# Kept-row selection as one accumulated count tile with a single matmul, and the ternary FFN weights transposed by DMA instead of on the tensor engine

A Trainium2 kernel in Tile, reviewed for correctness before it was run.

## The reference

~~~python
import numpy as np
import jax
import jax.numpy as jnp
def _softmax(x, axis=-1):
    return jax.nn.softmax(x, axis=axis)
def _gelu(x):
    return jax.nn.gelu(x, approximate=True)
def _silu(x):
    return jax.nn.silu(x)
def _sigmoid(x):
    return jax.nn.sigmoid(x)
def _layernorm(x, axis=-1, eps=1e-05):
    m = jnp.mean(x, axis=axis, keepdims=True)
    v = jnp.var(x, axis=axis, keepdims=True)
    return (x - m) / jnp.sqrt(v + eps)
def _scatter_add(tgt, idx, src, axis=0):
    return tgt.at[idx].add(src)
def _segment_sum(src, seg, n):
    return jax.ops.segment_sum(src, seg, n)
kernel_name = 'mk_flamingo_gated_d1_seqx_r2_6b4097'
def setup_inputs(seed: int=0):
    np.random.seed(seed)
    _w = jnp.asarray
    def _rec_inputs():
        import jax
        import jax.numpy as jnp
        _rk = jax.random.key(seed)
        x = 7.22e-05 + 1 * jax.random.normal(jax.random.fold_in(_rk, 1), (16, 224, 512), jnp.float32)
        _lenS = 224 - jax.random.randint(jax.random.fold_in(_rk, 7), (16,), 0, max(1, 224 // 4) + 1, jnp.int32)
        _lenS2 = 750 - jax.random.randint(jax.random.fold_in(_rk, 8), (16,), 0, max(1, 750 // 4) + 1, jnp.int32)
        _ctx_768P = jax.random.normal(jax.random.fold_in(_rk, 11), (16, 16, 384), jnp.float32)
        _ctx_768c = jax.random.dirichlet(jax.random.fold_in(_rk, 511), 0.3 * jnp.ones((16,), jnp.float32), (16, 750))
        _ctx_768t = jnp.einsum('bsk,bkd->bsd', _ctx_768c, _ctx_768P)
        _ctx_768t = _ctx_768t * jax.lax.rsqrt(jnp.mean(jnp.square(_ctx_768t)) + 1e-12) * 0.953939
        ctx_768 = -0.000191848 + 0.999787 * (_ctx_768t + 0.3 * jax.random.normal(jax.random.fold_in(_rk, 611), (16, 750, 384), jnp.float32))
        _validS = jnp.arange(224)[None, :] < _lenS[:, None]
        _validS2 = jnp.arange(750)[None, :] < _lenS2[:, None]
        _causal = jnp.tril(jnp.ones((224, 224), dtype=bool))
        mask_BxS2_bk0 = jnp.logical_not(jnp.broadcast_to(_validS2[:, :], (16, 750)))
        _g = jax.random.normal(jax.random.fold_in(_rk, 9001), (2, 1), jnp.float32)
        _g = jnp.sign(_g) * jnp.maximum(jnp.abs(_g), 1.0) + (_g == 0) * 1.0
        g_xattn = _g[0]
        g_ffn = _g[1]
        return (x, ctx_768, mask_BxS2_bk0, g_xattn, g_ffn)
    x, ctx_768, mask_BxS2_bk0, g_xattn, g_ffn = _rec_inputs()
    def _L0_xattn_setup():
        import jax, jax.numpy as jnp
        import numpy as np
        HEADS = 8
        DIM_HEAD = 64
        QUERY_DIM = 512
        CONTEXT_DIM = 384
        INNER = HEADS * DIM_HEAD
        key = jax.random.key(seed)
        ks = jax.random.split(key, 8)
        b, n, j = (4, 1024, 1024)
        x = jax.random.normal(ks[0], (b, n, QUERY_DIM), dtype=jnp.float32)
        context = jax.random.normal(ks[1], (b, j, CONTEXT_DIM), dtype=jnp.float32)
        mask = jax.random.randint(ks[2], (b, j), 0, 2).astype(jnp.bool_)
        W_q = jax.random.normal(ks[3], (QUERY_DIM, INNER), dtype=jnp.float32) / np.sqrt(QUERY_DIM)
        W_k = jax.random.normal(ks[4], (CONTEXT_DIM, INNER), dtype=jnp.float32) / np.sqrt(CONTEXT_DIM)
        W_v = jax.random.normal(ks[5], (CONTEXT_DIM, INNER), dtype=jnp.float32) / np.sqrt(CONTEXT_DIM)
        W_o = jax.random.normal(ks[6], (INNER, QUERY_DIM), dtype=jnp.float32) / np.sqrt(INNER)
        b_o = jax.random.normal(ks[7], (QUERY_DIM,), dtype=jnp.float32) * 0.01
        return {'x': x, 'context': context, 'mask': mask, 'W_q': W_q, 'W_k': W_k, 'W_v': W_v, 'W_o': W_o, 'b_o': b_o}
    _L0_xattn_all = _L0_xattn_setup()
    _L0_xattn_in = {k: v for k, v in _L0_xattn_all.items() if k in ('W_q', 'W_k', 'W_v', 'W_o', 'b_o')}
    del _L0_xattn_all
    def _L0_ffn_setup():
        import jax, jax.numpy as jnp
        import numpy as np
        EPS = 1e-05
        def rmsnorm(x):
            return x * jax.lax.rsqrt(jnp.mean(x * x, axis=-1, keepdims=True) + EPS)
        def act_quant(x):
            scale = 127.0 / jnp.clip(jnp.max(jnp.abs(x), axis=-1, keepdims=True), 1e-05)
            q = jnp.clip(jnp.round(x * scale), -128.0, 127.0) / scale
            return x + jax.lax.stop_gradient(q - x)
        def weight_quant(w):
            scale = 1.0 / jnp.clip(jnp.mean(jnp.abs(w)), 1e-05)
            q = jnp.clip(jnp.round(w * scale), -1.0, 1.0) / scale
            return w + jax.lax.stop_gradient(q - w)
        def bitlinear(x, w, b):
            xq = act_quant(rmsnorm(x))
            wq = weight_quant(w)
            return jnp.einsum('bsd,fd->bsf', xq, wq) + b
        key = jax.random.key(seed)
        k0, k1, k2 = jax.random.split(key, 3)
        B, S, D, F = (2, 4096, 512, 2048)
        x = jax.random.normal(k0, (B, S, D), dtype=jnp.float32)
        w1 = jax.random.normal(k1, (F, D), dtype=jnp.float32) * (1.0 / np.sqrt(D))
        b1 = jnp.zeros((F,), dtype=jnp.float32)
        w2 = jax.random.normal(k2, (D, F), dtype=jnp.float32) * (1.0 / np.sqrt(F))
        b2 = jnp.zeros((D,), dtype=jnp.float32)
        return {'x': x, 'w1': w1, 'b1': b1, 'w2': w2, 'b2': b2}
    _L0_ffn_all = _L0_ffn_setup()
    _L0_ffn_in = {k: v for k, v in _L0_ffn_all.items() if k in ('w1', 'b1', 'w2', 'b2')}
    del _L0_ffn_all
    return {'x': x, 'ctx_768': ctx_768, 'mask_BxS2_bk0': mask_BxS2_bk0, 'g_xattn': g_xattn, 'g_ffn': g_ffn, 'L0_xattn_W_q': _L0_xattn_in['W_q'], 'L0_xattn_W_k': _L0_xattn_in['W_k'], 'L0_xattn_W_v': _L0_xattn_in['W_v'], 'L0_xattn_W_o': _L0_xattn_in['W_o'], 'L0_xattn_b_o': _L0_xattn_in['b_o'], 'L0_ffn_w1': _L0_ffn_in['w1'], 'L0_ffn_b1': _L0_ffn_in['b1'], 'L0_ffn_w2': _L0_ffn_in['w2'], 'L0_ffn_b2': _L0_ffn_in['b2']}
def reference(x, ctx_768, mask_BxS2_bk0, g_xattn, g_ffn, L0_xattn_W_q, L0_xattn_W_k, L0_xattn_W_v, L0_xattn_W_o, L0_xattn_b_o, L0_ffn_w1, L0_ffn_b1, L0_ffn_w2, L0_ffn_b2):
    import jax
    import jax.numpy as jnp
    def _L0_xattn_ref(x, context, mask, W_q, W_k, W_v, W_o, b_o):
        import jax, jax.numpy as jnp
        import numpy as np
        HEADS = 8
        DIM_HEAD = 64
        QUERY_DIM = 512
        CONTEXT_DIM = 384
        INNER = HEADS * DIM_HEAD
        b, n, _ = x.shape
        j = context.shape[1]
        scale = DIM_HEAD ** (-0.5)
        q = (x @ W_q).reshape(b, n, HEADS, DIM_HEAD)
        k = (context @ W_k).reshape(b, j, HEADS, DIM_HEAD)
        v = (context @ W_v).reshape(b, j, HEADS, DIM_HEAD)
        sim = jnp.einsum('bihd,bjhd->bhij', q, k) * scale
        max_neg = -jnp.finfo(sim.dtype).max
        sim = jnp.where(mask[:, None, None, :], sim, max_neg)
        attn = jax.nn.softmax(sim, axis=-1)
        out = jnp.einsum('bhij,bjhd->bihd', attn, v).reshape(b, n, INNER)
        return out @ W_o + b_o
    def _L0_ffn_ref(x, w1, b1, w2, b2):
        import jax, jax.numpy as jnp
        import numpy as np
        EPS = 1e-05
        def rmsnorm(x):
            return x * jax.lax.rsqrt(jnp.mean(x * x, axis=-1, keepdims=True) + EPS)
        def act_quant(x):
            scale = 127.0 / jnp.clip(jnp.max(jnp.abs(x), axis=-1, keepdims=True), 1e-05)
            q = jnp.clip(jnp.round(x * scale), -128.0, 127.0) / scale
            return x + jax.lax.stop_gradient(q - x)
        def weight_quant(w):
            scale = 1.0 / jnp.clip(jnp.mean(jnp.abs(w)), 1e-05)
            q = jnp.clip(jnp.round(w * scale), -1.0, 1.0) / scale
            return w + jax.lax.stop_gradient(q - w)
        def bitlinear(x, w, b):
            xq = act_quant(rmsnorm(x))
            wq = weight_quant(w)
            return jnp.einsum('bsd,fd->bsf', xq, wq) + b
        h = bitlinear(x, w1, b1)
        h = jax.nn.gelu(h, approximate=False)
        return bitlinear(h, w2, b2)
    x = x + jnp.tanh(g_xattn[0]) * _L0_xattn_ref(_layernorm(x, axis=-1), ctx_768, mask_BxS2_bk0, L0_xattn_W_q, L0_xattn_W_k, L0_xattn_W_v, L0_xattn_W_o, L0_xattn_b_o)
    x = x + jnp.tanh(g_ffn[0]) * _L0_ffn_ref(_layernorm(x, axis=-1), L0_ffn_w1, L0_ffn_b1, L0_ffn_w2, L0_ffn_b2)
    return x
_drawn_inputs = setup_inputs
def setup_inputs(seed=0):
    import zlib
    import numpy as np
    out = dict(_drawn_inputs(seed))
    spreads = {'L0_ffn_b1': (0.0, 0.1), 'L0_ffn_b2': (0.0, 0.1)}
    factors = {'L0_xattn_b_o': 4.294}
    for name, (base, spread) in spreads.items():
        noise = np.random.default_rng([zlib.crc32(name.encode()), seed]).standard_normal(out[name].shape)
        drawn = base * np.exp(spread * noise) if base else spread * noise
        out[name] = jnp.asarray(drawn.astype(out[name].dtype))
    for name, factor in factors.items():
        out[name] = (out[name] * factor).astype(out[name].dtype)
    return out
~~~

## The kernel before

This version passed the check below.

Parts that the change does not touch are left out, as marked.

~~~python
from contextlib import ExitStack
import concourse.bass as bass
import concourse.tile as tile
from concourse import mybir
from concourse.masks import make_identity
from concourse._compat import with_exitstack
F32 = mybir.dt.float32
BF16 = mybir.dt.bfloat16
AF = mybir.ActivationFunctionType
ALU = mybir.AluOpType
AX = mybir.AxisListType
HEADS = 8
DH = 64
EPS = 1e-5
FMAX = 3.4028234663852886e38
RND = 12582912.0
GROUP = 4
CAPS = (192,) * 8 + (128,) * 8
F8 = mybir.dt.float8e4
def order_batches(ctx, tc, sh, mask, x, context):
    nc = tc.nc
    P = 128
    B, J = mask.shape
    S = x.shape[1]
    NJ = 6
    TJ = J // NJ
    const = sh.const
    sel = ctx.enter_context(tc.tile_pool(name="sel", bufs=1))
    ps = ctx.enter_context(tc.tile_pool(name="ps_sel", bufs=1, space=bass.MemoryType.PSUM))
    m8 = sel.tile([B, J], mask.dtype, name="m8")
    nc.sync.dma_start(m8, mask)
    m = sel.tile([B, J], BF16, name="m")
# ... lines 33 to 36 left out
    number = sel.tile([B, 1], F32, name="number")
    numbers(number, [[0, 1]], 0, 1)
    across = sel.tile([B, B], F32, name="across")
    numbers(across, [[1, B]], 0, 0)
    number_of = sel.tile([B, P], F32, name="number_of")
    numbers(number_of, [[0, P]], 0, 1)
    spread_no = sel.tile([P, 4, 8], F32, name="spread_no")
    start = sel.tile([P, B], F32, name="start")
    numbers(start, [[-S, B]], 0, 0)
    at = sel.tile([P, 4, 8], F32, name="at_token")
    numbers(at, [[7 * P, 4], [P, 8]], 0, 1)
    def spread(dst, src, first, second):
        by4 = src.rearrange("p (g s) -> p g s", s=4)
        first.tensor_copy(
# ... lines 51 to 56 left out
    sh.place = const.tile([P, 192], BF16, name="place")
    sh.place_f = const.tile([P, 320], BF16, name="place_f")
    spread(spread_no, start, nc.gpsimd, nc.gpsimd)
    nc.gpsimd.tensor_tensor(at, at, spread_no, ALU.add)
    tri = sel.tile([TJ, TJ], BF16, name="tri")
# ... lines 62 to 65 left out
    sh.one = one = const.tile([TJ, TJ], BF16, name="one")
    nc.gpsimd.memset(one, 1.0)
    cap = sel.tile([1, B], F32, name="cap")
    nc.gpsimd.memset(cap[:, :8], CAPS[0] + 0.5)
    nc.gpsimd.memset(cap[:, 8:], CAPS[8] + 0.5)
    kept = sel.tile([B, 1], F32, name="kept_of")
# ... lines 72 to 76 left out
    key = sel.tile([B, 1], F32, name="key")
    nc.vector.scalar_tensor_tensor(key, kept, float(B), number, ALU.mult, ALU.add)
    diag = sel.tile([B, B], F32, name="diag")
    nc.vector.tensor_scalar(diag, sh.ident[:B, :B], key, None, ALU.mult)
    pk = ps.tile([B, B], F32, name="pk")
    nc.tensor.matmul(pk, lhsT=sh.ones[:B, :B], rhs=diag, start=True, stop=True)
    above = sel.tile([B, B], F32, name="above")
    nc.vector.tensor_scalar(above, pk, key, None, ALU.is_gt)
    rank = sel.tile([B, 1], F32, name="rank")
    nc.vector.tensor_reduce(rank, above, AX.X, ALU.add)
    perm = sel.tile([B, B], F32, name="perm")
    nc.vector.tensor_scalar(perm, across, rank, None, ALU.is_equal)
    kept_bc = sel.tile([B, P], F32, name="kept_bc")
    nc.vector.tensor_scalar(kept_bc, sh.ones[:B, :], kept, None, ALU.mult)
    perm16 = sel.tile([B, B], BF16, name="perm16")
    nc.gpsimd.tensor_copy(perm16, perm)
    po = ps.tile([P, 2, B], F32, name="po")
    nc.tensor.matmul(po[:, 0, :], lhsT=kept_bc, rhs=perm, start=True, stop=True)
    nc.tensor.matmul(po[:, 1, :], lhsT=number_of, rhs=perm, start=True, stop=True)
    pm = ps.tile([P, NJ, B], F32, name="pm")
    for n in range(NJ):
        nc.tensor.matmul(pm[:TJ, n, :], lhsT=m[:, n * TJ : (n + 1) * TJ], rhs=perm16, start=True, stop=True)
    mT = sel.tile([TJ, NJ, B], BF16, name="mT")
    nc.scalar.copy(mT, pm[:TJ])
    pc = ps.tile([P, NJ, B], F32, name="pc")
# ... lines 102 to 104 left out
    sh.upto = const.tile([TJ, NJ, B], F32, name="upto")
    nc.scalar.copy(sh.upto, pc[:TJ])
    sh.slots = const.tile([P, 2, B], F32, name="slots")
    nc.vector.tensor_copy(sh.slots, po)
    odd = sel.tile([1, 2, B], F32, name="odd")
    nc.vector.tensor_tensor(odd[:, 0, :], sh.slots[0:1, 0, :], cap, ALU.is_gt)
    nc.vector.tensor_scalar(odd[:, 1, :], sh.slots[0:1, 0, :], 0.5, None, ALU.is_lt)
    odds = sel.tile([1, 1], F32, name="odds")
    nc.vector.tensor_reduce(odds, odd, AX.XY, ALU.add)
    n_odd = const.tile([1, 1], mybir.dt.int32, name="n_odd")
    nc.vector.tensor_copy(n_odd, odds)
    sh.first = const.tile([P, B], F32, name="first")
    nc.scalar.activation(sh.first, sh.slots[:, 1, :], AF.Copy, scale=float(J))
    where = sel.tile([P, 4, 8], F32, name="where")
    spread(where, sh.slots[:, 1, :], nc.vector, nc.gpsimd)
    sh.token = const.tile([P, 4, 8], mybir.dt.int32, name="token")
# ... lines 121 to 150 left out
):
    nc = tc.nc
    P = 128
    D = x.shape[2]
    C = context.shape[2]
    FF = w1.shape[0]
    ND, NC, NF = D // P, C // P, FF // P
    sh = Shared()
    sh.FF, sh.D = FF, D
    sh.const = const = ctx.enter_context(tc.tile_pool(name="const", bufs=1))
    sh.w1_dram, sh.w2_dram = w1, w2
    sh.ident = const.tile([P, P], F32, name="ident")
    sh.ident16 = const.tile([P, P], BF16, name="ident16")
    sh.ones = const.tile([P, P], F32, name="ones")
    sh.mhalf = const.tile([P, 2], F32, name="mhalf")
    sh.wk = const.tile([P, NC, D], F32, name="wk_sb")
    sh.wv = const.tile([P, NC, D], F32, name="wv_sb")
    sh.wq = const.tile([P, ND, D], F32, name="wq_sb")
    sh.wo = const.tile([P, ND, D], F32, name="wo_sb")
    sh.w1T = const.tile([P, ND, FF], F8, name="w1T")
    sh.w2T = const.tile([P, NF, D], F8, name="w2T")
    sh.bo = const.tile([P, D], F32, name="bo_bc")
    sh.b1 = const.tile([P, FF], F32, name="b1_bc")
    sh.b2 = const.tile([P, D], F32, name="b2_bc")
    sh.tgates = const.tile([P, 2], F32, name="tgates")
    gates = const.tile([P, 2], F32, name="gates")
# ... lines 177 to 207 left out
def ternary_weights(tc, sh, gen, evict):
    nc = tc.nc
    P = 128
    FF, D = sh.FF, sh.D
    w1, w2, w1T, w2T, ones, ident16, const = sh.w1_dram, sh.w2_dram, sh.w1T, sh.w2T, sh.ones, sh.ident16, sh.const
    inv_sw = []
    with tc.tile_pool(name="prep", bufs=2) as prep:
        NPC = 4
        W = FF * D // P // NPC
        for wi, wsrc in enumerate((w1, w2)):
            raws = []
            sums = const.tile([P, NPC], F32, name=f"wsums_{wi}")
            for k in range(NPC):
                raw = prep.tile([P, W], F32, tag="raw", name=f"raw_{wi}_{k}", bufs=6)
# ... lines 222 to 230 left out
            tot = const.tile([P, 1], F32, name=f"wtot_{wi}")
# ... lines 232 to 234 left out
            mean = const.tile([P, 1], F32, name=f"wmean_{wi}")
            nc.vector.tensor_scalar(mean, pt, 1.0 / (FF * D), 1e-5, ALU.mult, ALU.max)
            sw = const.tile([P, 1], F32, name=f"sw_{wi}")
            nc.vector.reciprocal(sw, mean)
            isw = const.tile([P, 1], F32, name=f"isw_{wi}")
            nc.vector.reciprocal(isw, sw)
            inv_sw.append(isw)
            for k in range(NPC):
# ... lines 243 to 245 left out
                wq16 = prep.tile([P, W], BF16, tag="wq16", name=f"wq16_{wi}_{k}")
# ... lines 247 to 266 left out
def dense_path(ctx, tc, sh, x, context, mask, out):
    nc = tc.nc
    P = 128
    B, S, D = x.shape
    _, J, C = context.shape
    FF = sh.FF
    NQ = 2
    TQ = S // NQ
    NJ = 6
    TJ = J // NJ
    JH = J // 2
    ND = D // P
    NC = C // P
    NF = FF // P
    NP = HEADS // 2
    NB = 512
# ... lines 283 to 286 left out
    pa = ctx.enter_context(tc.tile_pool(name="pa", bufs=1))
    ps_sim = ctx.enter_context(tc.tile_pool(name="ps_sim", bufs=2, space=bass.MemoryType.PSUM))
    ps_gen = ctx.enter_context(tc.tile_pool(name="ps_gen", bufs=3, space=bass.MemoryType.PSUM))
    ps_av = ctx.enter_context(tc.tile_pool(name="ps_av", bufs=1, space=bass.MemoryType.PSUM))
    turn = [0]
    def evict(dst, src):
        turn[0] += 1
        kind = {"saturate": False} if dst.dtype == F8 else {}
# ... lines 295 to 298 left out
    def gen(shape, dtype, name):
        return ps_gen.tile(shape, dtype, tag="gen", name=name)
    def load_context(b):
        ctx_sb = pa.tile([TJ, NJ, C], F32, tag="ctx", name=f"ctx_{b}")
# ... lines 303 to 306 left out
    def steps_context(b, ctx_sb=None):
        st = live.setdefault(b, {})
        def load():
            st["ctx"] = ctx_sb if ctx_sb is not None else load_context(b)
            st["ctxT"] = pa.tile([P, NC, J], F32, tag="ctxT", name=f"ctxT_{b}")
            st["kT"] = pa.tile([P, NP, J], F32, tag="kv", name=f"kT_{b}", bufs=3)
# ... lines 313 to 336 left out
    def values(b):
        st = live[b]
        v_sb = pa.tile([TJ, NJ, D], F32, tag="kv", name=f"v_{b}", bufs=3)
# ... lines 340 to 355 left out
    pb = ctx.enter_context(tc.tile_pool(name="pb", bufs=1))
    def small(name, n=1):
        return pb.tile([TQ, n], F32, tag=f"s{n}", name=name, bufs=24 if n == 1 else 4)
    def rsqrt_into(dst, src, scale):
        nc.gpsimd.tensor_scalar(dst, src, scale, EPS, ALU.mult, ALU.add)
        nc.gpsimd.tensor_tensor(dst, dst, mhalf[:TQ, 0:1], ALU.pow)
    def layernorm(dst, src, name):
        stats = small(f"bs_{name}", 6)
        nc.vector.bn_stats(stats, src)
# ... lines 365 to 369 left out
    def row(name):
        return pb.tile([TQ, D], F32, tag="row", name=name, bufs=4)
    def steps_query(b):
        st = live.setdefault(b, {})
        def load():
            st["y"] = []
            for q in range(NQ):
                y = pb.tile([TQ, D], F32, tag="y", name=f"y_{b}_{q}", bufs=2 * GROUP + 2)
                nc.sync.dma_start(y, x[b, q * TQ : (q + 1) * TQ, :])
                st["y"].append(y)
            mb = pb.tile([TQ, J], F32, tag="mask", name=f"mask_{b}", bufs=2)
# ... lines 381 to 383 left out
            st["qT"] = pb.tile([P, NP, S], F32, tag="qT", name=f"qT_{b}", bufs=2)
# ... lines 385 to 389 left out
        def trans(q):
            if q == 0:
                st["xnT"] = pb.tile([P, ND, S], F32, tag="xnT", name=f"xnT_{b}", bufs=1)
# ... lines 393 to 414 left out
    def scores(b, q, p):
        st = live[b]
        sims = [
            ps_sim.tile([TQ, 2, NB], F32, tag="sim", name=f"sim_{b}_{q}_{p}_{j}") for j in range(2)
# ... lines 419 to 428 left out
        if p == 0:
            st["sum", q] = pb.tile([TQ, HEADS], F32, tag="sum", name=f"sum_{b}_{q}", bufs=3)
        probs = []
        for j in range(2):
            pr = pb.tile([TQ, J], F32, tag="p", name=f"p_{b}_{q}_{p}_{j}", bufs=4)
# ... lines 434 to 450 left out
    def weighted(b, q, p, probs):
        st = live[b]
        pT = []
        for g in range(3):
# ... lines 455 to 460 left out
            t = pb.tile([TJ, 4, TQ], F32, tag="pT", name=f"pT_{b}_{q}_{p}_{g}", bufs=4)
            evict(t, pt)
            pT.append(t)
        if p == 0:
            st["av", q] = ps_av.tile([TQ, D], F32, tag="av", name=f"av_{b}_{q}")
# ... lines 466 to 476 left out
        if p == NP - 1:
            rec = pb.tile([TQ, HEADS], F32, tag="sum", name=f"rec_{b}_{q}", bufs=3)
# ... lines 479 to 487 left out
    def project(b, q):
# ... lines 489 to 494 left out
        xoT = pb.tile([P, ND, TQ], F32, tag="pT", name=f"xoT_{b}_{q}", bufs=4)
# ... lines 496 to 505 left out
    def quant_scales(src, ss, junk, n, isw, name):
# ... lines 507 to 514 left out
        nc.vector.reciprocal(sa, m)
        nc.vector.tensor_scalar(sa, sa, 127.0, None, ALU.mult)
        c = small(f"c_{name}")
        nc.vector.reciprocal(c, sa)
        nc.vector.tensor_scalar(c, c, isw[:TQ], None, ALU.mult)
        return r, sa, c
    def ffn_norm(b, q):
# ... lines 522 to 525 left out
        xq = pb.tile([TQ, D], BF16, tag="xq", name=f"xq_{nm}", bufs=2)
# ... lines 527 to 531 left out
    def ffn_up(b, q, f):
        nm = f"{b}_{q}"
        pt = gen([P, ND, TQ], BF16, f"xqp_{nm}")
        for d in range(ND):
            nc.tensor.transpose(pt[:, d, :], f["xq"][:, d * P : (d + 1) * P], ident16[:TQ, :TQ])
        xqT = pb.tile([P, ND, TQ], BF16, tag="xqT", name=f"xqT_{nm}", bufs=2)
        evict(xqT, pt)
        h = pa.tile([TQ, FF], F32, tag="kv", name=f"h_{nm}", bufs=3)
        for g in range(FF // (2 * NB)):
            ph = ps_sim.tile([TQ, 2, NB], F32, tag="sim", name=f"hp_{nm}_{g}")
            for i in range(2):
                at = (2 * g + i) * NB
                for d in range(ND):
                    nc.tensor.matmul(
                        ph[:, i, :],
                        lhsT=xqT[:, d, :],
                        rhs=w1T[:, d, at : at + NB],
                        start=(d == 0),
                        stop=(d == ND - 1),
# ... lines 551 to 556 left out
        hq = pb.tile([TQ, FF], BF16, tag="hq", name=f"hq_{nm}", bufs=2)
# ... lines 558 to 562 left out
    def ffn_down(b, q, f):
        nm = f"{b}_{q}"
        hqT = pb.tile([P, NF, TQ], BF16, tag="hqT", name=f"hqT_{nm}", bufs=1)
        for g in range(NF // 8):
            pt = gen([P, 8, TQ], BF16, f"hqp_{nm}_{g}")
            for i in range(8):
                at = (8 * g + i) * P
                nc.tensor.transpose(pt[:, i, :], f["hq"][:, at : at + P], ident16[:TQ, :TQ])
            evict(hqT[:, 8 * g : 8 * g + 8, :], pt)
        po = gen([TQ, D], F32, f"fp_{nm}")
        for k in range(NF):
            nc.tensor.matmul(
                po, lhsT=hqT[:, k, :], rhs=w2T[:, k, :], start=(k == 0), stop=(k == NF - 1)
            )
        o = row(f"fo_{nm}")
        nc.vector.scalar_tensor_tensor(o, po, f["c2"], b2_bc, ALU.mult, ALU.add)
        nc.vector.scalar_tensor_tensor(o, o, tgates[:, 1:2], live[b]["y"][q], ALU.mult, ALU.add)
        nc.sync.dma_start(out[b, q * TQ : (q + 1) * TQ, :], o)
    for step in steps_query(0):
        step()
    NU = NQ * NP
    for g0 in range(0, B, GROUP):
# ... lines 585 to 587 left out
        todo = []
        late = []
        for i, (b, q, p) in enumerate(units):
            if q == 0 and p == 0:
# ... lines 592 to 598 left out
            todo = todo[n:]
            after = scores(*units[i + 1]) if i + 1 < len(units) else None
            while late:
                project(*late.pop())
            weighted(b, q, p, probs)
            if p == NP - 1:
                late.append((b, q))
            probs = after
        while late:
            project(*late.pop())
        tiles = [(b, q) for b in batches for q in range(NQ)]
        f = {0: ffn_norm(*tiles[0])}
# ... lines 611 to 619 left out
def compact_path(ctx, tc, sh, x, context, out, late_loads):
    nc = tc.nc
    P = 128
    B, S, D = x.shape
    _, J, C = context.shape
    FF = sh.FF
    NQ = 2
    TQ = S // NQ
    NJ = 6
    TJ = J // NJ
    ND = D // P
    NC = C // P
    NF = FF // P
    NP = HEADS // 2
    NB = 512
    NTOK = B * S // P
    RING = 4 * S
    I32 = mybir.dt.int32
    I16 = mybir.dt.int16
    ident, ident16 = sh.ident, sh.ident16
    w1T, w2T = sh.w1T, sh.w2T
    pa = ctx.enter_context(tc.tile_pool(name="pa", bufs=1))
    ps_sim = ctx.enter_context(tc.tile_pool(name="ps_sim", bufs=2, space=bass.MemoryType.PSUM))
    ps_gen = ctx.enter_context(tc.tile_pool(name="ps_gen", bufs=4, space=bass.MemoryType.PSUM))
    load = {"v": 0.0, "s": 0.0}
    latest = {}
    def evict(dst, src, cols):
        kind = {"saturate": False} if dst.dtype == F8 else {}
        v, s = 80 + 1.2 * cols, 90 + 1.0 * cols
        if load["v"] + v <= load["s"] + s:
            load["v"] += v
            latest["v"] = nc.vector.tensor_copy(dst, src, **kind).ins
        else:
            load["s"] += s
            latest["s"] = nc.scalar.copy(dst, src, **kind).ins
    def gen(shape, dtype, name):
        return ps_gen.tile(shape, dtype, tag="gen", name=name)
    def wide(shape, dtype, name):
        return ps_sim.tile(shape, dtype, tag="sim", name=name)
    def numbers(tile, pattern, base, step):
        nc.gpsimd.iota(
            tile, pattern=pattern, base=base, channel_multiplier=step, allow_small_or_imprecise_dtypes=True
        )
    def pow_half(dst):
        nc.gpsimd.tensor_tensor(dst, dst, sh.mhalf[:, : dst.shape[1]], ALU.pow)
    last = []
    def small(name, n=2):
        if last:
            return pa.tile([P, n], F32, tag=f"last{n}", name=name, bufs=24 if n == 2 else 6)
        return pa.tile([P, n], F32, tag=f"s{n}", name=name, bufs=24 if n == 2 else 6)
# ... lines 670 to 672 left out
    out_rows = out.rearrange("b s d -> (b s) d")
    def fetch_x(dst, t):
        nc.gpsimd.indirect_dma_start(
            out=dst,
            out_offset=None,
            in_=x_rows,
            in_offset=bass.IndirectOffsetOnAxis(ap=token(t), axis=0),
            bounds_check=B * S - 1,
            oob_is_err=False,
        )
    live = [{} for _ in range(B + 1)]
    kctx = context.rearrange("b j c -> (b j) c")
    def rows_of(s, t):
        return min(CAPS[s] - t * P, P)
    def select(s):
        st = live[s]
        cap = CAPS[s]
        nt = 2 if cap > P else 1
        ind = pa.tile([TJ, NJ, 192], BF16, tag="ind", name=f"ind_{s}", bufs=1)
        for n in range(NJ):
            nc.vector.tensor_scalar(ind[:, n, :cap], sh.place[:TJ, :cap], sh.upto[:, n, s : s + 1], None, ALU.is_ge)
        load["v"] += 6 * 170
        pi = gen([P, 2], F32, f"pi_{s}")
        for t in range(nt):
            rows = rows_of(s, t)
            for n in range(NJ):
                nc.tensor.matmul(
                    pi[:rows, t : t + 1],
                    lhsT=ind[:, n, t * P : t * P + rows],
                    rhs=sh.one[:, 0:1],
                    start=(n == 0),
                    stop=(n == NJ - 1),
                )
        keys = pa.tile([P, 2], I32, tag="keys", name=f"keys_{s}", bufs=3)
        for t in range(nt):
            rows = rows_of(s, t)
            nc.vector.tensor_scalar(
                keys[:rows, t : t + 1],
                pi[:rows, t : t + 1],
                float(J - 1),
                sh.first[:rows, s : s + 1],
                ALU.min,
                ALU.add,
            )
        st["keys"] = keys
        mb = pa.tile([TQ, 320], F32, tag="mask", name=f"mask_{s}", bufs=1)
        nm = 320 if nt > 1 else P
        nc.vector.tensor_scalar(
            mb[:, :nm], sh.place_f[:TQ, :nm], sh.slots[:TQ, 0, s : s + 1], -FMAX, ALU.is_ge, ALU.mult
        )
        st["mask"] = mb
    def gather(s):
        st = live[s]
        nt = 2 if CAPS[s] > P else 1
        kept = pa.tile([P, 2, C], F32, tag="ctx", name=f"ctx_{s}", bufs=2)
        for t in range(nt):
            rows = rows_of(s, t)
            nc.gpsimd.indirect_dma_start(
                out=kept[:rows, t, :],
                out_offset=None,
                in_=kctx,
                in_offset=bass.IndirectOffsetOnAxis(ap=st["keys"][:rows, t : t + 1], axis=0),
                bounds_check=B * J - 1,
                oob_is_err=False,
            )
        st["ctx"] = kept
    def context_pieces(s):
        st = live[s]
        cap = CAPS[s]
        nt = 2 if cap > P else 1
        def trans(c0, c1):
            if c0 == 0:
                st["ctxT"] = pa.tile([P, NC, 192], F32, tag="ctxT", name=f"ctxT_{s}", bufs=1)
                st["kT"] = pa.tile([P, NP, 320], F32, tag="kT", name=f"kT_{s}", bufs=2)
                st["v"] = pa.tile([P, D], F32, tag="v", name=f"v_{s}", bufs=2)
            pt = gen([P, c1 - c0, cap], F32, f"ctxp_{s}_{c0}")
            for c in range(c0, c1):
                for t in range(nt):
                    rows = rows_of(s, t)
                    nc.tensor.transpose(
                        pt[:, c - c0, t * P : t * P + rows],
                        st["ctx"][:rows, t, c * P : (c + 1) * P],
                        ident[:rows, :rows],
                    )
            evict(st["ctxT"][:, c0:c1, :cap], pt, (c1 - c0) * cap)
        def keys(p0):
            pk = gen([P, 2, cap], F32, f"kp_{s}_{p0}")
            for p in (p0, p0 + 1):
                for c in range(NC):
                    nc.tensor.matmul(
                        pk[:, p - p0, :],
                        lhsT=sh.wk[:, c, p * P : (p + 1) * P],
                        rhs=st["ctxT"][:, c, :cap],
                        start=(c == 0),
                        stop=(c == NC - 1),
                    )
            evict(st["kT"][:, p0 : p0 + 2, :cap], pk, 2 * cap)
            if cap > P:
                evict(st["kT"][DH:, p0 : p0 + 2, 192:], pk[DH:, :, :P], 2 * P)
        def values():
            pv = gen([P, D], F32, f"vp_{s}")
            for c in range(NC):
                nc.tensor.matmul(
                    pv, lhsT=st["ctxT"][:, c, :P], rhs=sh.wv[:, c, :], start=(c == 0), stop=(c == NC - 1)
                )
            evict(st["v"], pv, D)
        def values_rest():
            pv = gen([P, NP, DH], F32, f"vr_{s}")
# ... lines 781 to 790 left out
            st["v_rest"] = pa.tile([P, NP, DH], F32, tag="v_rest", name=f"v_rest_{s}", bufs=2)
            evict(st["v_rest"], pv, D // 2)
        pieces = [(0.5 * nt, lambda: trans(0, 2)), (0.3 * nt, lambda: trans(2, 3))]
        pieces += [(0.01 * cap, lambda p=p: keys(p)) for p in (0, 2)]
        pieces.append((1.5, values))
        if nt > 1:
# ... lines 797 to 799 left out
    def fetch(i):
        xp = pa.tile([P, 2, D], F32, tag="x", name=f"x_{i}", bufs=3)
# ... lines 802 to 804 left out
    def norm(i, ks=(0, 1)):
# ... lines 806 to 809 left out
        for k in ks:
            st = small(f"bs_{name}_{k}", 6)
            nc.vector.bn_stats(st, xp[:, k, :])
            nc.vector.bn_aggr(mv[:, k, :], st)
            load["v"] += 850
        rstd = small(f"rs_{name}")
        nc.gpsimd.tensor_scalar(rstd[:, part], mv[:, part, 1], 1.0, EPS, ALU.mult, ALU.add)
# ... lines 817 to 823 left out
    def norm_first(k):
# ... lines 825 to 829 left out
        rstd = small(f"rs_x0_{k}")
        nc.vector.tensor_scalar(rstd[:, :1], mv[:, 1:2], EPS, None, ALU.add)
        power = nc.gpsimd.tensor_tensor(rstd[:, :1], rstd[:, :1], sh.mhalf[:, :1], ALU.pow)
        nc.vector.tensor_scalar(xp[:, k, :], xp[:, k, :], mv[:, 0:1], rstd[:, :1], ALU.subtract, ALU.mult)
        return power.ins
    def slot_xnT(s):
        if "xnT" not in live[s]:
            live[s]["xnT"] = pa.tile([P, ND, S], F32, tag="xnT", name=f"xnT_{s}", bufs=2)
        return live[s]["xnT"]
    def turn(t):
# ... lines 840 to 843 left out
        while a < (t + 1) * P:
            s = a // S
            b = min((t + 1) * P, (s + 1) * S)
            evict(
                slot_xnT(s)[:, :, a - s * S : b - s * S],
                pt[:, :, a - t * P : b - t * P],
# ... lines 850 to 852 left out
    def query_pieces(s):
        st = live[s]
        def query(p):
            if p == 0:
                st["qT"] = pa.tile([P, NP, S], F32, tag="qT", name=f"qT_{s}", bufs=2)
            pq = gen([P, 2, S], F32, f"qp_{s}_{p}")
            for i in range(2):
                for d in range(ND):
# ... lines 861 to 866 left out
                    )
            evict(st["qT"][:, p : p + 2, :], pq, 2 * S)
        pieces = [(0.4, lambda t=t: turn(t)) for t in tiles_of(s)]
        pieces += [(3.0, lambda p=p: query(p)) for p in (0, 2)]
        return pieces
    def tiles_of(s):
        return range(-(-s * S // P), -(-(s + 1) * S // P))
    def norm_pieces(s):
        pieces = []
        for t in tiles_of(s):
            if t % 2 == 0:
                pieces.append((0.0, lambda t=t: norm(t // 2)))
                if t // 2 + 2 < NTOK // 2:
                    pieces.append((0.0, lambda t=t: fetch(t // 2 + 2)))
        return pieces
    UNITS = [(q, u) for u in range(2) for q in range(NQ)]
    def scores(s, n):
# ... lines 884 to 898 left out
        probs = pa.tile([TQ, 4, 192], F32, tag="p", name=f"p_{s}_{n}", bufs=3)
        total = small(f"sum_{s}_{n}", 4)
        for i in range(2):
            for j in range(2):
                h = 2 * i + j
                nmax = pa.tile([TQ, 1], F32, tag="nm", name=f"nm_{s}_{n}_{h}", bufs=12)
# ... lines 905 to 933 left out
    def turn_probs(s, n):
# ... lines 935 to 938 left out
        if n == 0:
            st["pT"] = pa.tile([P, 12, S], F32, tag="pT", name=f"pT_{s}", bufs=1)
# ... lines 941 to 953 left out
    xoT = pa.tile([P, NP, RING], F32, name="xoT")
# ... lines 955 to 988 left out
    def attention_pieces(s):
# ... lines 990 to 998 left out
        pieces += [(t, lambda n=n: turn_probs(s, n)) for n in (0, 1)]
        pieces += [(c, lambda: both(2)), (3.0, wait)]
        pieces += [(t, lambda n=n: turn_probs(s, n)) for n in (2, 3)]
        pieces += [(1.0, wait), (a, lambda: weighted(s))]
        return pieces
    pairs = {}
    late = {}
    def residual(i):
        f = pairs[i] = {}
        f["y"] = y = late["rows"].tile([P, 2, D], F32, tag="y", name=f"y_{i}", bufs=3)
# ... lines 1009 to 1034 left out
    def normalise(i, ks=(0, 1)):
# ... lines 1036 to 1040 left out
        if ks[0] == 0:
            if last:
                fx = pa.tile([P, NP, 320], F32, tag="kT", name=f"fx_{i}", bufs=2)
                f["fx"] = fx.rearrange("p n k -> p (n k)")[:, : 2 * D].rearrange("p (k d) -> p k d", k=2)
            else:
                f["fx"] = late["rows"].tile([P, 2, D], F32, tag="hq", name=f"fx_{i}", bufs=3)
            f["xq"] = pa.tile([P, 2, D], BF16, tag="xq", name=f"xq_{i}", bufs=3)
            f["xqT"] = pa.tile([P, 2 * ND, P], BF16, tag="xq", name=f"xqT_{i}", bufs=3)
# ... lines 1049 to 1057 left out
        for k in ks:
            nc.vector.tensor_scalar(xq.bitcast(I16)[:, k, :], fx[:, k, :], scale[:, k : k + 1], None, ALU.mult)
        nc.vector.tensor_copy(xq[:, part, :], xq.bitcast(I16)[:, part, :])
        nc.sync.dma_start_transpose(
            out=xqT[:, ks[0] * ND : (ks[-1] + 1) * ND, :], in_=xq[:, part, :].rearrange("p n d -> p (n d)")
        )
# ... lines 1064 to 1067 left out
        for k in ks:
            f["c1", k] = c[:, k : k + 1]
            nc.gpsimd.tensor_tensor(y[:, k, :], y[:, k, :], sh.b2, ALU.add)
        load["v"] += len(ks) * (850 + 340 + 667 + 450 + 220)
    def up(i, k, g):
        f = pairs[i]
        if g == 0:
            f["h", k] = pa.tile([P, FF], F32, tag="h", name=f"h_{i}_{k}", bufs=2)
        h = f["h", k]
        ph = wide([P, 2, NB], F32, f"hp_{i}_{k}_{g}")
        for n in range(2):
            at = (2 * g + n) * NB
            for d in range(ND):
                nc.tensor.matmul(
                    ph[:, n, :],
                    lhsT=f["xqT"][:, k * ND + d, :],
                    rhs=w1T[:, d, at : at + NB],
                    start=(d == 0),
                    stop=(d == ND - 1),
# ... lines 1087 to 1090 left out
        )
        load["v"] += 1280
    def gelu(i, ks=(0, 1)):
        f = pairs[i]
# ... lines 1095 to 1100 left out
        for k in ks:
            h = f["h", k]
            nc.vector.tensor_reduce(amax[:, k : k + 1], h, AX.X, ALU.max, apply_absolute_value=True)
            scale = quantiser(amax, slice(k, k + 1), 1e-5 * EPS**0.5, f"2_{i}_{k}")
            hq = late["rows"].tile([P, FF], BF16, tag="hq", name=f"hq_{i}_{k}", bufs=3)
            nc.vector.tensor_scalar(hq.bitcast(I16), h, scale[:, k : k + 1], None, ALU.mult)
            nc.vector.tensor_copy(hq, hq.bitcast(I16))
            f["hqT", k] = hqT = late["rows"].tile([P, NF, P], BF16, tag="hqT", name=f"hqT_{i}_{k}", bufs=2)
            nc.sync.dma_start_transpose(out=hqT, in_=hq)
        for k in ks:
            nc.scalar.activation(f["h", k], f["h", k], AF.Square, accum_out=ss[:, k : k + 1])
# ... lines 1112 to 1115 left out
        for k in ks:
            f["c2", k] = c[:, k : k + 1]
        load["v"] += len(ks) * (2282 + 1280 + 690)
        load["s"] += len(ks) * 2 * 1910 + 2600
    def gelu_half(i, k, g):
        f = pairs[i]
# ... lines 1122 to 1124 left out
        nc.scalar.activation(half, half, AF.Gelu)
        nc.vector.tensor_reduce(f["a", k][:, g : g + 1], half, AX.X, ALU.max, apply_absolute_value=True)
    def quantise_halves(i, k):
        f = pairs[i]
# ... lines 1129 to 1133 left out
        hq = late["rows"].tile([P, FF], BF16, tag="hq", name=f"hq_{i}_{k}", bufs=3)
        f["hqT", k] = hqT = late["rows"].tile([P, NF, P], BF16, tag="hqT", name=f"hqT_{i}_{k}", bufs=2)
        for g in range(2):
            cols = slice(2 * g * NB, 2 * (g + 1) * NB)
            nc.vector.tensor_scalar(hq.bitcast(I16)[:, cols], h[:, cols], scale[:, part], None, ALU.mult)
            nc.vector.tensor_copy(hq[:, cols], hq.bitcast(I16)[:, cols])
            nc.sync.dma_start_transpose(out=hqT[:, g * NF // 2 : (g + 1) * NF // 2, :], in_=hq[:, cols])
        ss = small(f"ss_{i}_{k}")
        nc.scalar.activation(h, h, AF.Square, accum_out=ss[:, part])
# ... lines 1143 to 1146 left out
    def down(i, k):
        f = pairs[i]
        po = gen([P, D], F32, f"fp_{i}_{k}")
        for n in range(NF):
            nc.tensor.matmul(
                po, lhsT=f["hqT", k][:, n, :], rhs=w2T[:, n, :], start=(n == 0), stop=(n == NF - 1)
            )
        y = f["y"][:, k, :]
        nc.vector.scalar_tensor_tensor(y, po, f["c2", k], y, ALU.mult, ALU.add)
        load["v"] += 700
        nc.gpsimd.indirect_dma_start(
            out=out_rows,
            out_offset=bass.IndirectOffsetOnAxis(ap=token(2 * i + k), axis=0),
            in_=y,
            in_offset=None,
            bounds_check=B * S - 1,
            oob_is_err=False,
        )
    NPAIR = NTOK // 2
    def up_pieces(i):
        p = []
        for k in range(2):
            p += [(1.8, lambda g=g, k=k: up(i, k, g)) for g in range(2)]
            p.append((0.0, lambda k=k: gelu(i, (k,))))
        return p
    def down_pieces(i):
        return [(3.5, lambda k=k: down(i, k)) for k in range(2)]
    def project_pieces(i):
        p = [(1.8, lambda k=k: project(i, k)) for k in range(2)]
        return p + [(0.0, lambda: normalise(i))]
    W = 1024
    NPC = FF * D // P // W
    sh.isw = [None, None]
    raws = {}
    weight_sums = []
    def load_weights(wi, c):
        raws[wi, c] = raw = late["raw"].tile([P, W], F32, tag="raw", name=f"raw_{wi}_{c}", bufs=NPC)
        if wi == 0 and c == 0:
            nc.scalar.copy(raw[0:1, 0:1], live[0]["ctx"][0:1, 0, 0:1])
        if wi == 0:
            return nc.sync.dma_start(
                raw.rearrange("p (a d) -> p a d", d=D),
                sh.w1_dram[c * 2 * P : (c + 1) * 2 * P, :].rearrange("(a p) d -> p a d", p=P),
            ).ins
        at = c % 2 * W
        return nc.sync.dma_start(raw, sh.w2_dram[c // 2 * P : (c // 2 + 1) * P, at : at + W]).ins
    def sum_weights(wi, c):
        if c == 0:
            weight_sums.append(pa.tile([P, NPC], F32, name=f"wsums_{wi}"))
        if c == 1:
            late["junk"] = pa.tile([P, FF], F32, tag="h", name=f"junk_{wi}", bufs=2)
        raw = raws[wi, c]
        if c % 2 == 0:
            nc.vector.tensor_reduce(
                weight_sums[wi][:, c : c + 1], raw, AX.X, ALU.add, apply_absolute_value=True
            )
        else:
            nc.scalar.activation(late["junk"][:, :W], raw, AF.Abs, accum_out=weight_sums[wi][:, c : c + 1])
    weight_scale = [None, None]
    def scale_weights(wi):
        tot = small(f"wtot_{wi}")
        nc.vector.tensor_reduce(tot[:, 0:1], weight_sums[wi], AX.X, ALU.add)
        pt = gen([P, 1], F32, f"wtotp_{wi}")
        nc.tensor.matmul(pt, lhsT=sh.ones, rhs=tot[:, 0:1], start=True, stop=True)
        mean = small(f"wmean_{wi}")
        nc.vector.tensor_scalar(mean[:, 0:1], pt, 1.0 / (FF * D), 1e-5, ALU.mult, ALU.max)
        sw = pa.tile([P, 1], F32, name=f"sw_{wi}")
        nc.vector.reciprocal(sw, mean[:, 0:1])
        isw = pa.tile([P, 1], F32, name=f"isw_{wi}")
        nc.vector.reciprocal(isw, sw)
        if wi == 0:
            nc.vector.tensor_scalar(isw, isw, 1.0 / 127.0, None, ALU.mult)
        else:
            nc.vector.tensor_scalar(isw, isw, sh.tgates[:, 1:2], 1.0 / 127.0, ALU.mult, ALU.mult)
        weight_scale[wi] = sw
        sh.isw[wi] = isw
    quantised = {}
    def round_weights(wi, c):
        raw = raws.pop((wi, c))
        quantised[wi, c] = w16 = pa.tile([P, W], BF16, tag="xq", name=f"w16_{wi}_{c}", bufs=3)
        nc.vector.tensor_scalar(raw, raw, weight_scale[wi], 1.0, ALU.mult, ALU.min)
        nc.vector.tensor_scalar(w16.bitcast(I16), raw, -1.0, None, ALU.max)
        nc.vector.tensor_copy(w16, w16.bitcast(I16))
        load["v"] += 1700
    def turn_weights(wi, c):
        w16 = quantised.pop((wi, c))
        pt = gen([P, 8, P], BF16, f"wp_{wi}_{c}")
        if wi == 0:
            for d in range(ND):
                for a in range(2):
                    at = a * D + d * P
                    nc.tensor.transpose(pt[:, 2 * d + a, :], w16[:, at : at + P], ident16)
            evict(w1T[:, :, c * 2 * P : (c + 1) * 2 * P], pt.rearrange("p (d a) f -> p d (a f)", d=ND), 8 * P)
        else:
            for f in range(8):
                nc.tensor.transpose(pt[:, f, :], w16[:, f * P : (f + 1) * P], ident16)
            f = c % 2 * 8
            evict(w2T[:, f : f + 8, c // 2 * P : (c // 2 + 1) * P], pt, 8 * P)
    def weight_pieces(wi):
        p = []
        if wi == 1:
            p += [(0.0, lambda: scale_weights(1))]
        for c in range(NPC + 2):
            if c < NPC:
                p += [(0.2, lambda c=c: round_weights(wi, c))]
                if wi == 0:
                    p += [(0.0, lambda c=c: load_weights(1, c))]
            if c > 1:
                p += [(0.6, lambda c=c: turn_weights(wi, c - 2))]
                if wi == 0:
                    p += [(0.0, lambda c=c: sum_weights(1, c - 2))]
        return p
    def merge(*streams):
        streams = [s for s in streams if s]
        total = [max(sum(c for c, _ in s), 0.1) for s in streams]
        done = [0.0] * len(streams)
        pos = [0] * len(streams)
        while True:
            left = [n for n in range(len(streams)) if pos[n] < len(streams[n])]
            if not left:
                return
            n = min(left, key=lambda n: done[n] / total[n])
            cost, piece = streams[n][pos[n]]
            piece()
# ... lines 1271 to 1288 left out
    with tc.issue_after(norm_first(1)):
        fetch(1)
        gather(1)
        fetch(2)
    late["stage"] = ExitStack()
    late["raw"] = late["stage"].enter_context(tc.tile_pool(name="raw", bufs=1))
    with tc.issue_after(load_weights(0, 0)):
# ... lines 1296 to 1302 left out
    with ExitStack() as behind:
# ... lines 1304 to 1315 left out
        held = [sh.wo[0:1, 0, 0:1], sh.wo[0:1, 2, 0:1], sh.wo[P // 2 : P // 2 + 1, 2, 0:1]]
        for dst in held + [sh.bo[0:1, 0:1], sh.b1[0:1, 0:1], sh.b2[0:1, 0:1]]:
            nc.scalar.copy(dst, weight_sums[0][0:1, NPC - 1 : NPC])
    late_loads(True)
    projected = raised = lowered = 0
    for s in range(B):
        other = norm_pieces(s + 2) if s + 2 < B else []
        if s + 2 < B:
            other.append((0.0, lambda s=s: gather(s + 2)))
        if s + 3 < B:
            other.append((0.0, lambda s=s: select(s + 3)))
        if s + 1 < B:
            other += weave(context_pieces(s + 1), query_pieces(s + 1))
# ... lines 1329 to 1331 left out
        else:
            complete = 256 * (projected + 1) <= S * s
            if projected == 0:
                nc.gpsimd.tensor_scalar(sh.bo, sh.bo, sh.tgates[:, 0:1], None, ALU.mult)
                nc.gpsimd.tensor_scalar(sh.b2, sh.b2, sh.tgates[:, 1:2], None, ALU.mult)
            if complete:
                flow.append((0.0, lambda i=projected: residual(i)))
            if s == B - 1:
                flow += project_pieces(projected)
# ... lines 1341 to 1355 left out
        if s == 1:
            late["stage"].close()
            late["rows"] = ctx.enter_context(tc.tile_pool(name="rows", bufs=1))
        if s + 1 < B:
# ... lines 1360 to 1377 left out
_INS = [
# ... lines 1379 to 1382 left out
_OUTS = [((16, 224, 512), "float32")]
def kernel(**inputs):
# ... lines 1385 to 1391 left out
    for name in _INS:
        a = _np.ascontiguousarray(inputs[name])
        arrays[f"in_{name}_dram"] = a
        args.append(nc.dram_tensor(f"in_{name}_dram", a.shape, _mybir.dt.from_np(a.dtype), kind="ExternalInput").ap())
    for i, (shape, dtype) in enumerate(_OUTS):
        dt = _mybir.dt.from_np(_np.dtype(dtype))
        args.append(nc.dram_tensor(f"out_{i}_dram", shape, dt, kind="ExternalOutput").ap())
# ... lines 1399 to 1404 left out
~~~

## The change

The change takes work off the tensor engine and out of PSUM in the compact path. `select` adds its six indicator planes on VectorE into one small bf16 tile, so one matmul per row tile replaces a chain of six. `turn_weights` transposes each rounded bf16 weight chunk with a DMA transpose into a staging tile in the `raw` pool. It then copies that tile into the fp8 `w1T` or `w2T` layout, with a permuted view for `w1T`.

~~~diff
--- before.py
+++ after.py
@@ -687,23 +687,21 @@
     def select(s):
         st = live[s]
         cap = CAPS[s]
         nt = 2 if cap > P else 1
-        ind = pa.tile([TJ, NJ, 192], BF16, tag="ind", name=f"ind_{s}", bufs=1)
-        for n in range(NJ):
-            nc.vector.tensor_scalar(ind[:, n, :cap], sh.place[:TJ, :cap], sh.upto[:, n, s : s + 1], None, ALU.is_ge)
-        load["v"] += 6 * 170
+        ind = pa.tile([TJ, 192], BF16, tag="ind", name=f"ind_{s}", bufs=2)
+        nc.vector.tensor_scalar(ind[:, :cap], sh.place[:TJ, :cap], sh.upto[:, 0, s : s + 1], None, ALU.is_ge)
+        for n in range(1, NJ):
+            nc.vector.scalar_tensor_tensor(
+                ind[:, :cap], sh.place[:TJ, :cap], sh.upto[:, n, s : s + 1], ind[:, :cap], ALU.is_ge, ALU.add
+            )
+        load["v"] += 6 * 260
         pi = gen([P, 2], F32, f"pi_{s}")
         for t in range(nt):
             rows = rows_of(s, t)
-            for n in range(NJ):
-                nc.tensor.matmul(
-                    pi[:rows, t : t + 1],
-                    lhsT=ind[:, n, t * P : t * P + rows],
-                    rhs=sh.one[:, 0:1],
-                    start=(n == 0),
-                    stop=(n == NJ - 1),
-                )
+            nc.tensor.matmul(
+                pi[:rows, t : t + 1], lhsT=ind[:, t * P : t * P + rows], rhs=sh.one[:, 0:1], start=True, stop=True
+            )
         keys = pa.tile([P, 2], I32, tag="keys", name=f"keys_{s}", bufs=3)
         for t in range(nt):
             rows = rows_of(s, t)
             nc.vector.tensor_scalar(
@@ -1229,20 +1227,16 @@
         nc.vector.tensor_copy(w16, w16.bitcast(I16))
         load["v"] += 1700
     def turn_weights(wi, c):
         w16 = quantised.pop((wi, c))
-        pt = gen([P, 8, P], BF16, f"wp_{wi}_{c}")
+        wT = late["raw"].tile([P, 8, P], BF16, tag="wT", name=f"wT_{wi}_{c}", bufs=2)
+        nc.sync.dma_start_transpose(out=wT, in_=w16)
         if wi == 0:
-            for d in range(ND):
-                for a in range(2):
-                    at = a * D + d * P
-                    nc.tensor.transpose(pt[:, 2 * d + a, :], w16[:, at : at + P], ident16)
-            evict(w1T[:, :, c * 2 * P : (c + 1) * 2 * P], pt.rearrange("p (d a) f -> p d (a f)", d=ND), 8 * P)
+            dst = w1T[:, :, c * 2 * P : (c + 1) * 2 * P].rearrange("p d (a f) -> p a d f", a=2)
+            evict(dst, wT.rearrange("p (a d) f -> p a d f", a=2), 8 * P)
         else:
-            for f in range(8):
-                nc.tensor.transpose(pt[:, f, :], w16[:, f * P : (f + 1) * P], ident16)
             f = c % 2 * 8
-            evict(w2T[:, f : f + 8, c // 2 * P : (c // 2 + 1) * P], pt, 8 * P)
+            evict(w2T[:, f : f + 8, c // 2 * P : (c // 2 + 1) * P], wT, 8 * P)
     def weight_pieces(wi):
         p = []
         if wi == 1:
             p += [(0.0, lambda: scale_weights(1))]
@@ -1251,9 +1245,9 @@
                 p += [(0.2, lambda c=c: round_weights(wi, c))]
                 if wi == 0:
                     p += [(0.0, lambda c=c: load_weights(1, c))]
             if c > 1:
-                p += [(0.6, lambda c=c: turn_weights(wi, c - 2))]
+                p += [(0.2, lambda c=c: turn_weights(wi, c - 2))]
                 if wi == 0:
                     p += [(0.0, lambda c=c: sum_weights(1, c - 2))]
         return p
     def merge(*streams):
~~~

## The check

The check is the build for the chip, then a run in the instruction-level simulator with its race detector on. The run must end, and the outputs must be finite and agree with the reference within bounds. The ways it can end:

A. it passes
B. a data race: two accesses to the same memory (SBUF, PSUM or DRAM) that nothing orders, a PSUM bank conflict among them
C. a semaphore race: a wait that different increments can meet, or an increment or clear that is not ordered with a wait and can change what the wait sees
D. deadlock or hang: instructions wait on each other for ever, whether the build finds the cycle, the simulator stops, or the run times out
E. NaN or inf turns up in an output or on the way
F. wrong values: finite, but they differ from the reference by more than the check allows
G. a read of memory that was never written or still holds another tile's data, or an access out of bounds
H. the build refuses the kernel: no space, an operand or instruction that the hardware rules do not allow, or a check of the builder such as low-precision accumulation
I. the chip stops the program with an error

## The review, before the run

**SBUF space (least trusted).** The staging tile `wT` is [128, 8, 128] bf16, 2048 B per partition, with `bufs=2`, so it adds 4096 B to the `raw` pool. That pool already holds 8 × 4096 = 32768 B. `ind` shrinks from 6·192·2 = 2304 B to 2 × 384 = 768 B, so the net growth is 2560 B.

Summing the visible tiles, padded to 32 B:
- `const` is about 61.1 KB. The weights give 6144·2 + 8192·4, and the biases give 2048 + 8192 + 2048.
- `pa` was about 114.7 KB, led by `h` 16384, `xoT` 14336, `x` 12288, `pT` 10752 and `kT` 10240.
- `raw` was 32.8 KB.

That is about 208.5 KB before and 211.0 KB after. The Trainium skill's SBUF page leaves 224 − 16 = 208 KiB = 212992 B. About 1.9 KB remains for tiles in the lines left out, which appear to be small statistics. It fits, but narrowly. The later `rows` pool (12288 + 12288 + 8192 = 32768 B) is smaller than the enlarged `raw`, so it does not set the peak.

**Lifetime of `raw`.** `late["raw"].tile` is now also called from `turn_weights`, including the last two calls for `wi == 1`. The pool closes at `if s == 1: late["stage"].close()`. `round_weights(1, c)` already reads `raw` tiles in the same piece list, so that list likely ran before the close. This rests partly on omitted lines.

**DMA transpose layout.** The call maps [128, 1024] to [128, 8, 128], the same shape `normalise` already uses for `xqT`. It gives `wT[q, n, r] = w16[r, 128n + q]`.
- For w1, `raw` holds row (2c + a)·128 + p at column a·512 + d·128 + q, so n = 4a + d. The source view `"p (a d) f -> p a d f"` and the destination view `"p d (a f) -> p a d f"` agree element by element. The destination steps are 128, 2048 and 1: three free dimensions, which fits an engine operand.
- For w2, n = f, and `w2T[:, f : f + 8, ...]` matches the old PSUM order.
- The data is 2-byte, has 128 partitions and is issued from `nc.sync`. All visible transposes use that one queue, so two streams cannot meet in the crossbar.

**Slots and ordering.** `w16` uses tag `xq` with three buffers. `round_weights(c)` needs the slot of chunk c−3, whose DMA was issued one step earlier. `wT` for chunk c needs the copy of chunk c−2, also earlier in program order. `load_weights(1, c)` on the same queue waits for its slot on `round_weights(0, c)`. No cycle exists. Tile orders round → DMA → copy → matmul and holds a slot until the DMA has finished. `rows` tiles that reuse the addresses wait for the release of `wT`.

**Selection arithmetic.** `scalar_tensor_tensor` computes (`place` ≥ `upto[n]`) + `ind`, in place, with identical patterns for input and output. The first plane is a plain write of `ind[:, :cap]`, so nothing unwritten is read. Values are integers up to 6, exact in bf16. The column sum is at most 6·125 = 750, exact in fp32 PSUM. It equals the old sum over `n`, because addition over planes and partitions commutes.

**PSUM in `select`.** Each `pi` column is now one `start=True, stop=True` matmul. The second start clears bits in the bank and leaves the first column's data. The old code also began the second column's group in that bank with a start. `pi[:rows, t : t + 1]` is read only on rows that were written.

**Builder rules.** The bf16 add is elementwise, with no reduction or accumulator output, so a low-precision accumulation check should not apply. The operands share start partition 0. The fp8 copy keeps `saturate: False`, and the values −1, 0 and 1 are exact.

**PE and banks.** The `gen` ring is used less, and no new PSUM tile appears.

Chances: A 80%, B 3%, C 1%, D 3%, E 1%, F 2%, G 2%, H 7%, I 1%.

Forecast: A

## The result

The version passed the check.

## An earlier try

An earlier version of this change deadlocked:

~~~text
DeadlockException: Deadlock detected!
Tile x_5_873 (needed by I-876, InstDMACopy from kernel.py::675) is waiting for a slot of tag 'x' of pool 'pa' (bufs=3); all of that tag's slots are held by x_2_285, x_3_472, x_4_520.
Tile mask_2_492 (needed by I-493, InstTensorScalarPtr from kernel.py::718) is waiting for a slot of tag 'mask' of pool 'pa' (bufs=1); all of that tag's slots are held by mask_1_253.
Tile wT_0_0_603 (needed by I-604, InstDmaTransposeAnt from kernel.py::1232) is waiting for a slot of tag 'xq' of pool 'pa' (bufs=3); all of that tag's slots are held by w16_0_0_558, w16_0_1_564, w16_0_2_580.
Tile raw_1_3_686 (needed by I-687, InstDMACopy from kernel.py::1190) is waiting for a slot of tag 'raw' of pool 'raw' (bufs=8); all of that tag's slots are held by raw_0_3_302, raw_0_4_304, raw_0_5_306, raw_0_6_308, raw_0_7_310, raw_1_0_562, raw_1_1_578, raw_1_2_601.
Tile ctx_4_1224 (needed by I-1227, InstDMACopy from kernel.py::728) is waiting for a slot of tag 'ctx' of pool 'pa' (bufs=2); all of that tag's slots are held by ctx_2_527, ctx_3_880.
[cut]
~~~

From that version to this one:

~~~diff
--- before.py
+++ after.py
@@ -1222,19 +1222,19 @@
     def round_weights(wi, c):
         raw = raws.pop((wi, c))
         quantised[wi, c] = w16 = pa.tile([P, W], BF16, tag="xq", name=f"w16_{wi}_{c}", bufs=3)
         nc.vector.tensor_scalar(raw, raw, weight_scale[wi], 1.0, ALU.mult, ALU.min)
         nc.vector.tensor_scalar(w16.bitcast(I16), raw, -1.0, None, ALU.max)
         nc.vector.tensor_copy(w16, w16.bitcast(I16))
         load["v"] += 1700
     def turn_weights(wi, c):
         w16 = quantised.pop((wi, c))
-        wT = pa.tile([P, 8, P], BF16, tag="xq", name=f"wT_{wi}_{c}", bufs=3)
+        wT = late["raw"].tile([P, 8, P], BF16, tag="wT", name=f"wT_{wi}_{c}", bufs=2)
         nc.sync.dma_start_transpose(out=wT, in_=w16)
         if wi == 0:
             dst = w1T[:, :, c * 2 * P : (c + 1) * 2 * P].rearrange("p d (a f) -> p a d f", a=2)
             evict(dst, wT.rearrange("p (a d) f -> p a d f", a=2), 8 * P)
         else:
             f = c % 2 * 8
             evict(w2T[:, f : f + 8, c // 2 * P : (c // 2 + 1) * P], wT, 8 * P)
     def weight_pieces(wi):
         p = []
~~~

## Which parts matter

Each of these was run through the same check:

- the change without its part at lines 691 to 694 (from `ind = pa.tile([TJ, NJ, 192], BF16, tag="ind", name=f"ind_{s}", bufs=1)`) of the kernel before: was refused by the build ("IndexError: slice (Some(0), Some(128), None) for dimension 1 is out of range [0, 6] for [125, 6, 192] /   line 1391, in kernel: flamingo_gated_kernel(tc, *args) /   line 203, in flamingo_gated_kernel: compact_path(stage, tc, sh, x, context, out, late_loads)")
- the change without its part at lines 698 to 705 (from `for n in range(NJ):`) of the kernel before: was refused by the build ("IndexError: too many indices for AP: access pattern is 2-dimensional, but 3 were indexed /   line 1399, in kernel: flamingo_gated_kernel(tc, *args) /   line 203, in flamingo_gated_kernel: compact_path(stage, tc, sh, x, context, out, late_loads)")
- the change without its part at lines 1233 to 1244 (from `pt = gen([P, 8, P], BF16, f"wp_{wi}_{c}")`) of the kernel before: passed the check

## Why

**Slots.** The place that could most easily have failed is the staging tile of the DMA transpose, and the earlier try decides it. `NPC` is 2048·512/128/1024 = 8. For each `c`, `weight_pieces` emits `round_weights(wi, c)` and, when `c > 1`, then `turn_weights(wi, c - 2)`. In code order `w16_0_0`, `w16_0_1` and `w16_0_2` are therefore written before the first `wT`.

In the earlier try `wT` shared tag `xq` with `bufs=3`. The tool reports `wT_0_0_603` waiting while the slots "are held by w16_0_0_558, w16_0_1_564, w16_0_2_580".
- `w16_0_0` comes earlier in code, and its slot is free only after the transpose that reads it. That transpose is the instruction waiting for a slot.
- `w16_0_1` and `w16_0_2` are read by later transposes. Their own `wT` tiles come behind `wT_0_0` in the same tag.

The waiter thus held up all three holders.

The wait of `raw_1_3` follows from this. `load_weights(1, 3)` needs the slot of `raw_0_3`, which `round_weights(0, 3)` frees. That rounding needs an `xq` slot behind `wT_0_0`. The printed list is cut, and its `x`, `mask` and `ctx` entries are not traced here.

In the passing version `late["raw"].tile([P, 8, P], BF16, tag="wT", ..., bufs=2)` gives the output its own slots. `wT_0_0` takes an empty one, the transpose runs, and `w16_0_0` is released for `w16_0_3`. From the third on, each `wT` needs for its slot the copy out of an earlier `wT`, which stands earlier in code. `normalise` also uses tag `xq`, but its `residual` takes tiles from `late["rows"]`, which is opened when `raw` is closed.

**Space.** The pass shows that 4096 B per partition for `wT` fits. How much was left is not shown, because some tiles stand in lines left out.

**Layout.** For w1, column a·512 + d·128 + q of `w16` becomes block n = 4a + d. `wT.rearrange("p (a d) f -> p a d f", a=2)` reads that order, and `dst` is permuted to match. Keeping the old PSUM order `(d a)` would have mixed the blocks and given finite wrong weights (not run).

**Selection.** The first plane is a plain write of `ind[:, :cap]`. The other five are added in place. Entries reach at most 6, which bf16 holds exactly, and column sums at most 6·125 = 750, which fp32 holds exactly. Starting the adding loop at 0 in place of that plain write would have read an unwritten tile (not run).

Each column of `pi` is now one matmul with `start=True, stop=True`. By the Trainium skill's "PSUM — Partial Sum Buffer", a start clears bits over the bank but not data, so the second column's start leaves the first column's result.

**Runs with a part left out.** The old tile with the new matmul, and the new tile with the old matmul, were both refused with an `IndexError` on `ind`. They show that the two halves of `select` must go together, and nothing about values. Without the part at lines 1233 to 1244 the version passed, so the selection change stands without the DMA transpose. No run shows the DMA transpose with the old selection, or the old cost 0.6 with the new transpose.

## On a chip

The Trainium skill's "DMA: Bandwidth & Descriptors" says that transposes in flight from two descriptor streams can silently corrupt both destinations. Every DMA transpose visible in the code is issued from `nc.sync`, so one stream is in play as far as the printed code goes. No run here shows whether the kernel is faster with the DMA path than with the tensor-engine transposes.

## The review in hindsight

The forecast was right. The deciding step was the slot count: "`round_weights(c)` needs the slot of chunk c−3, whose DMA was issued one step earlier", and "`wT` for chunk c needs the copy of chunk c−2, also earlier in program order". Both agree with the order of `weight_pieces`, and the earlier try shows that this was a place where the change could deadlock.

The statement that `load_weights(1, c)` waits for its slot on `round_weights(0, c)` also fits the tool's list. There `raw_1_3` waits while `raw_0_3` is still held.

The review put its least trust in SBUF space. The pass confirms the fit but not the estimated 1.9 KB of slack.

One small omission: the `xq` count names only `w16`, although `normalise` allocates from the same tag. It closes in one line, since `residual` needs `late["rows"]`, which opens only after `late["stage"].close()`.

## What to carry to other kernels

When a transform gains an SBUF output, count how many of its inputs are written before the first output. If input and output share a tag and those inputs already fill `bufs`, the first output can never get a slot, as the earlier try here showed. A software lag between producing and consuming pieces raises that count. A separate tag for the output removes this cycle, but the waits on its own slots must be counted in turn, and its bytes must be fitted into the pool.
